# Attention output projection, residual add and second layernorm statistics: split into per-query-tile steps and spread over the head loop

A Trainium2 kernel in raw Bass, reviewed for correctness before it was run.

## The reference

~~~python
import numpy as np
import jax
import jax.numpy as jnp
def _softmax(x, axis=-1):
    return jax.nn.softmax(x, axis=axis)
def _gelu(x):
    return jax.nn.gelu(x, approximate=True)
def _silu(x):
    return jax.nn.silu(x)
def _sigmoid(x):
    return jax.nn.sigmoid(x)
def _layernorm(x, axis=-1, eps=1e-05):
    m = jnp.mean(x, axis=axis, keepdims=True)
    v = jnp.var(x, axis=axis, keepdims=True)
    return (x - m) / jnp.sqrt(v + eps)
def _scatter_add(tgt, idx, src, axis=0):
    return tgt.at[idx].add(src)
def _segment_sum(src, seg, n):
    return jax.ops.segment_sum(src, seg, n)
kernel_name = 'mk_flamingo_gated_d1_seqx_r8_8b3bd0'
def setup_inputs(seed: int=0):
    np.random.seed(seed)
    _w = jnp.asarray
    def _rec_inputs():
        import jax
        import jax.numpy as jnp
        _rk = jax.random.key(seed)
        x = 7.22e-05 + 1 * jax.random.normal(jax.random.fold_in(_rk, 1), (2, 256, 256), jnp.float32)
        _lenS = 256 - jax.random.randint(jax.random.fold_in(_rk, 7), (2,), 0, max(1, 256 // 4) + 1, jnp.int32)
        _lenS2 = 512 - jax.random.randint(jax.random.fold_in(_rk, 8), (2,), 0, max(1, 512 // 4) + 1, jnp.int32)
        _ctx_512P = jax.random.normal(jax.random.fold_in(_rk, 11), (2, 16, 64), jnp.float32)
        _ctx_512c = jax.random.dirichlet(jax.random.fold_in(_rk, 511), 0.3 * jnp.ones((16,), jnp.float32), (2, 512))
        _ctx_512t = jnp.einsum('bsk,bkd->bsd', _ctx_512c, _ctx_512P)
        _ctx_512t = _ctx_512t * jax.lax.rsqrt(jnp.mean(jnp.square(_ctx_512t)) + 1e-12) * 0.953939
        ctx_512 = -0.000514642 + 1.00011 * (_ctx_512t + 0.3 * jax.random.normal(jax.random.fold_in(_rk, 611), (2, 512, 64), jnp.float32))
        _g = jax.random.normal(jax.random.fold_in(_rk, 9001), (2, 1), jnp.float32)
        _g = jnp.sign(_g) * jnp.maximum(jnp.abs(_g), 1.0) + (_g == 0) * 1.0
        g_xattn = _g[0]
        g_ffn = _g[1]
        return (x, ctx_512, g_xattn, g_ffn)
    x, ctx_512, g_xattn, g_ffn = _rec_inputs()
    def _L0_xattn_setup():
        import jax, jax.numpy as jnp
        import numpy as np
        B, S, H, NH, L = (2, 256, 256, 16, 64)
        HD = H // NH
        key = jax.random.key(seed)
        k1, k2, k3, k4, k5 = jax.random.split(key, 5)
        scale = 0.02
        return {'q': jax.random.normal(k1, (B, S, H), dtype=jnp.float32), 'latent_kv': jax.random.normal(k2, (B, S, L), dtype=jnp.float32), 'Wq': jax.random.normal(k3, (H, H), dtype=jnp.float32) * scale, 'Wkv_expand': jax.random.normal(k4, (2 * H, L), dtype=jnp.float32) * scale, 'Wout': jax.random.normal(k5, (H, H), dtype=jnp.float32) * scale}
    _L0_xattn_all = _L0_xattn_setup()
    _L0_xattn_in = {k: v for k, v in _L0_xattn_all.items() if k in ('Wq', 'Wkv_expand', 'Wout')}
    del _L0_xattn_all
    def _L0_ffn_setup():
        import jax, jax.numpy as jnp
        import numpy as np
        TOP_K = 8
        CAPACITY = 128
        key = jax.random.key(seed)
        k1, k2, k3, k4 = jax.random.split(key, 4)
        B, S, H, E, I = (2, 128, 256, 64, 96)
        hidden_states = jax.random.normal(k1, (B, S, H), dtype=jnp.float32)
        router_weight = jax.random.normal(k2, (E, H), dtype=jnp.float32) * 0.02
        gate_up_proj = jax.random.normal(k3, (E, H, 2 * I), dtype=jnp.float32) * 0.02
        down_proj = jax.random.normal(k4, (E, I, H), dtype=jnp.float32) * 0.02
        return {'hidden_states': hidden_states, 'router_weight': router_weight, 'gate_up_proj': gate_up_proj, 'down_proj': down_proj}
    _L0_ffn_all = _L0_ffn_setup()
    _L0_ffn_in = {k: v for k, v in _L0_ffn_all.items() if k in ('router_weight', 'gate_up_proj', 'down_proj')}
    del _L0_ffn_all
    return {'x': x, 'ctx_512': ctx_512, 'g_xattn': g_xattn, 'g_ffn': g_ffn, 'L0_xattn_Wq': _L0_xattn_in['Wq'], 'L0_xattn_Wkv_expand': _L0_xattn_in['Wkv_expand'], 'L0_xattn_Wout': _L0_xattn_in['Wout'], 'L0_ffn_router_weight': _L0_ffn_in['router_weight'], 'L0_ffn_gate_up_proj': _L0_ffn_in['gate_up_proj'], 'L0_ffn_down_proj': _L0_ffn_in['down_proj']}
def reference(x, ctx_512, g_xattn, g_ffn, L0_xattn_Wq, L0_xattn_Wkv_expand, L0_xattn_Wout, L0_ffn_router_weight, L0_ffn_gate_up_proj, L0_ffn_down_proj):
    import jax
    import jax.numpy as jnp
    def _L0_xattn_ref(q, latent_kv, Wq, Wkv_expand, Wout):
        import jax, jax.numpy as jnp
        import numpy as np
        B, S, H, NH, L = (2, 256, 256, 16, 64)
        HD = H // NH
        b, sq, _ = q.shape
        sk = latent_kv.shape[1]
        qp = q @ Wq.T
        kv = latent_kv @ Wkv_expand.T
        k, v = jnp.split(kv, 2, axis=-1)
        qh = qp.reshape(b, sq, NH, HD).transpose(0, 2, 1, 3)
        kh = k.reshape(b, sk, NH, HD).transpose(0, 2, 1, 3)
        vh = v.reshape(b, sk, NH, HD).transpose(0, 2, 1, 3)
        inv_sqrt_d = 1.0 / jnp.sqrt(jnp.float32(HD))
        scores = jnp.einsum('bhqd,bhkd->bhqk', qh, kh) * inv_sqrt_d
        causal = jnp.tril(jnp.ones((sq, sk), dtype=bool))
        scores = jnp.where(causal, scores, jnp.finfo(scores.dtype).min)
        attn = jax.nn.softmax(scores, axis=-1)
        out = jnp.einsum('bhqk,bhkd->bhqd', attn, vh)
        out = out.transpose(0, 2, 1, 3).reshape(b, sq, H)
        return out @ Wout.T
    def _L0_ffn_ref(hidden_states, router_weight, gate_up_proj, down_proj):
        import jax, jax.numpy as jnp
        import numpy as np
        TOP_K = 8
        CAPACITY = 128
        B, S, H = hidden_states.shape
        E = router_weight.shape[0]
        K, C = (TOP_K, CAPACITY)
        x = hidden_states.reshape(-1, H)
        logits = x @ router_weight.T
        probs = jax.nn.softmax(logits, axis=-1)
        topw, topi = jax.lax.top_k(probs, K)
        topw = topw / jnp.sum(topw, axis=-1, keepdims=True)
        flat_e = topi.reshape(-1)
        oh = jax.nn.one_hot(flat_e, E, dtype=jnp.int32)
        pos = jnp.take_along_axis(jnp.cumsum(oh, axis=0), flat_e[:, None], axis=1)[:, 0] - 1
        x_rep = jnp.repeat(x, K, axis=0)
        xe = jnp.zeros((E, C, H), x.dtype).at[flat_e, pos].set(x_rep, mode='drop')
        gu = jnp.einsum('ech,ehf->ecf', xe, gate_up_proj)
        g, u = jnp.split(gu, 2, axis=-1)
        h = jax.nn.silu(g) * u
        ye = jnp.einsum('eci,eih->ech', h, down_proj)
        valid = pos < C
        y_flat = jnp.where(valid[:, None], ye[flat_e, jnp.minimum(pos, C - 1)], 0.0)
        y = jnp.sum(y_flat.reshape(-1, K, H) * topw.reshape(-1, K)[..., None], axis=1)
        return y.reshape(B, S, H)
    x = x + jnp.tanh(g_xattn[0]) * _L0_xattn_ref(_layernorm(x, axis=-1), ctx_512, L0_xattn_Wq, L0_xattn_Wkv_expand, L0_xattn_Wout)
    x = x + jnp.tanh(g_ffn[0]) * _L0_ffn_ref(_layernorm(x, axis=-1), L0_ffn_router_weight, L0_ffn_gate_up_proj, L0_ffn_down_proj)
    return x
_drawn_inputs = setup_inputs
def setup_inputs(seed=0):
    import zlib
    import numpy as np
    out = dict(_drawn_inputs(seed))
    spreads = {}
    factors = {'L0_xattn_Wq': 8.0,
     'L0_xattn_Wkv_expand': 2.689,
     'L0_xattn_Wout': 2.8,
     'L0_ffn_router_weight': 8.0,
     'L0_ffn_gate_up_proj': 8.0,
     'L0_ffn_down_proj': 8.0}
    for name, (base, spread) in spreads.items():
        noise = np.random.default_rng([zlib.crc32(name.encode()), seed]).standard_normal(out[name].shape)
        drawn = base * np.exp(spread * noise) if base else spread * noise
        out[name] = jnp.asarray(drawn.astype(out[name].dtype))
    for name, factor in factors.items():
        out[name] = (out[name] * factor).astype(out[name].dtype)
    return out
~~~

## The kernel before

This version passed the check below.

Parts that the change does not touch are left out, as marked.

~~~python
from contextlib import ExitStack
import concourse.bass as bass
from concourse import mybir
ALU = mybir.AluOpType
ACT = mybir.ActivationFunctionType
AX = mybir.AxisListType
F32 = mybir.dt.float32
BF16 = mybir.dt.bfloat16
F32R = mybir.dt.float32r
U32 = mybir.dt.uint32
P = 128
B, S, H = 2, 256, 256
NH, HD, L = 16, 16, 64
E, I, TOPK, CAP = 64, 96, 8, 128
TILES = B * S // P
QT = S // P
KC = H // P
HP = 32
GROUPS = NH * HD // P
RESERVED = 32
HEADS = B * NH
EPS = 1e-5
BIG = 1e30
WORK = 4352
FAR = 16384
NO_TOKEN = 1024
IDS = 5
XE_RING = Y_RING = 4
UNROLL = 4
LOOKAHEAD = 8
EARLY = 40
CHUNK = 4
SCORES = 4
ROWS = TILES * TOPK
ADDS_FROM = EARLY + 4
TWO_ADDS_FROM = 56
class Expert:
# ... lines 38 to 41 left out
    def plus(self, d):
        return Expert(self.i, self.slot + d)
    def from_(self, first):
        return not self.static or self.e >= first
    def exists(self):
        return not self.static or 0 <= self.e < E
def pipeline(eng, step, before_reserved=lambda: None):
    for s in range(-LOOKAHEAD, UNROLL):
# ... lines 50 to 64 left out
def flamingo_moe(nc, x, ctx_kv, g_xattn, g_ffn, wq, wkv, wout, router, gate_up, down, out):
    with ExitStack() as stack:
        def sb(name, shape, dt=F32):
            return stack.enter_context(nc.sbuf_tensor(name, shape, dt))
        def sem(name):
            return stack.enter_context(nc.semaphore(name))
        bank = [stack.enter_context(nc.psum_tensor(f"bank{i}", [P, 512], F32)) for i in range(8)]
        xn2_dram = nc.dram_tensor("xn2_dram", (TILES * P, H), F32, kind="Internal").ap()
        ye_dram = nc.dram_tensor("ye_dram", (EARLY * CAP, H), F32, kind="Internal").ap()
        gate_w = sb("gate_w", [P, E, KC * 2 * I])
        down_w = sb("down_w", [I, E, H])
        x_sb = sb("x_sb", [P, TILES, H])
        xn = sb("xn", [P, TILES, H])
        ident = sb("ident", [P, P])
# ... lines 79 to 85 left out
        head_rows = sb("head_rows", [P, P // HD])
        tgates = sb("tgates", [P, 2])
        eps = sb("eps", [P, 1])
        stats = sb("stats", [P, TILES, 6])
        mv = sb("mv", [P, TILES, 2])
        std = sb("std", [P, TILES])
        rstd = sb("rstd", [P, TILES])
        rmin = sb("rmin", [P, HEADS, QT])
        rsum = sb("rsum", [P, HEADS, QT])
        rrec = sb("rrec", [P, HEADS, QT])
        place1 = sb("place1", [P, TILES, E])
        slot_token = sb("slot_token", [P, E], U32)
# ... lines 98 to 106 left out
        work = sb("work", [P, WORK])
        def carver(tensor, words):
            used = [0]
            def take(n, dt=F32, parts=P):
                a = tensor[0:parts, used[0]:used[0] + n]
                used[0] += n
                assert used[0] <= words
                return a if dt == F32 else a.bitcast(dt)
            return take
        def carver(tensor, words):
            used = [0]
            def take(n, dt=F32, parts=P):
                a = tensor[0:parts, used[0]:used[0] + n]
                used[0] += n
                assert used[0] <= words
                return a if dt == F32 else a.bitcast(dt)
            return take
        take = carver(gate_w[:, RESERVED:E, :].rearrange("p e n -> p (e n)"), (E - RESERVED) * KC * 2 * I)
        qT = take(GROUPS * B * S).rearrange("p (g t) -> p g t", g=GROUPS)
        kT = take(NH * B * S).rearrange("p (h t) -> p h t", h=NH)
        v_sb = take(TILES * NH * HP).rearrange("p (t h w) -> p t h w", t=TILES, w=HP)
        xnT = take(KC * B * S).rearrange("p (k t) -> p k t", k=KC)
        take = carver(xe[:].rearrange("p r n -> p (r n)"), XE_RING * H)
# ... lines 130 to 135 left out
        wout_sb = take(KC * H).rearrange("p (o i) -> p o i", o=KC)
        wout_pad = take(KC * NH * HP).rearrange("p (o h d) -> p o h d", o=KC, d=HP)
        wkT = take(H, parts=L)
        wvT = take(H, parts=L)
        take(H)
        woT = take(4 * H).rearrange("p (g n) -> p g n", g=4)
        take = carver(work, WORK)
        take(4 * S)
        score = [take(3 * P) for _ in range(SCORES)]
        probT = [take(3 * P) for _ in range(2)]
        take = carver(work, WORK)
        attT = take(4 * S).rearrange("p (g t) -> p g t", g=4)
        xn2T = [take(KC * P).rearrange("p (k t) -> p k t", k=KC) for _ in range(2)]
        take = carver(work, WORK)
# ... lines 150 to 165 left out
        C_EXPERTS = -(-ROWS * H // (KC * 2 * I))
# ... lines 167 to 177 left out
        xn_done, xnT_done = sem("xn_done"), sem("xnT_done")
        std_done, var_done = sem("std_done"), sem("var_done")
        k_mm, v_mm, v_done, q_mm, q_done = sem("k_mm"), sem("v_mm"), sem("v_done"), sem("q_mm"), sem("q_done")
        scored, masked, exped, probs_turned = (sem(n) for n in ("scored", "masked", "exped", "probs_turned"))
        inverted, scaled = sem("inverted"), sem("scaled")
        probT_act, probT_dve, pv_done = (sem(n) for n in ("probT_act", "probT_dve", "pv_done"))
        attT_done, projected, x1_done = (sem(n) for n in ("attT_done", "projected", "x1_done"))
        tanh_done, xn2_done, xn2_stored = sem("tanh_done"), sem("xn2_done"), sem("xn2_stored")
        xn2_turned, xn2T_done, logits_done = sem("xn2_turned"), sem("xn2T_done"), sem("logits_done")
# ... lines 187 to 206 left out
        def _(sp):
            sp.dma_start(x_sb[:], x_tiles).then_inc(x_in, 16)
            sp.dma_start(wkv_sb, wkv.rearrange("(r p) l -> p r l", p=P)).then_inc(wkv_in, 16)
            for b in range(B):
                sp.dma_start(ctx_sb[:, QT * b:QT * b + QT, :],
                             ctx_kv[b, 0:S, :].rearrange("(t p) l -> p t l", p=P)).then_inc(ctx_in, 16)
            sp.dma_start(wq_sb, wq.rearrange("(o p) i -> p o i", p=P)).then_inc(wq_in, 16)
# ... lines 214 to 242 left out
        def _(pool):
# ... lines 244 to 281 left out
            for n in range(HEADS):
                pool.wait_ge(inverted, n + 1)
                for qt, cols in enumerate((slice(0, P), slice(P, 3 * P))):
                    part = score[n % SCORES][:, cols]
                    pool.tensor_scalar(part, part, rrec[:, n, qt:qt + 1], 1.0, ALU.mult, ALU.mult).then_inc(scaled, 1)
            pool.wait_ge(pv_done, HEADS)
            pool.memset(xe[:], 0.0).then_inc(xe_cleared, 1)
# ... lines 289 to 324 left out
            while c < ROWS:
                gather_rows(c)
                c += 1
        @block.tensor
        def _(pe):
            def turn_blocks(pairs, signal):
                for src, d in pairs:
                    k, m = src.shape
                    last = nc.tensor.transpose(d, src, ident[0:k, 0:k])
                last.then_inc(signal, 1)
            pe.wait_ge(ident_built, 2)
# ... lines 336 to 344 left out
            for g in range(GROUPS):
                nc.tensor.matmul(bank[4 + g][:], wkT[:, g * P:g * P + P], ctxT, start=True, stop=True).then_inc(k_mm, 1)
            pe.wait_ge(router_in, 16)
            turn_blocks([(router_sb[:, k * P:k * P + P], bank[3][:, k * E:k * E + E]) for k in range(KC)], turned)
            pe.wait_ge(wqT_done, 1)
            for t in range(TILES):
                last = nc.tensor.matmul(bank[t // 2][:, (t % 2) * H:(t % 2) * H + H], ctxT[:, t * P:t * P + P], wvT,
                                        start=True, stop=True)
                if t % 2:
                    last.then_inc(v_mm, 1)
            pe.wait_ge(xn_done, TILES)
            pe.wait_ge(rT_done, 1)
            for k in range(KC):
                turn_blocks([(xn[:, t, k * P:k * P + P], bank[2 + k][:, t * P:t * P + P])
                             for t in range(TILES)], turned)
            pe.wait_ge(wout_padded, KC)
            pe.wait_ge(v_done, 2)
            for o in range(KC):
                turn_blocks([(wout_pad[:, o, 4 * g:4 * g + 4, :].rearrange("p h d -> p (h d)"),
                              bank[o][:, g * P:g * P + P]) for g in range(4)], turned)
            pe.wait_ge(xnT_done, KC)
            for g in range(GROUPS):
                for k in range(KC):
                    last = nc.tensor.matmul(bank[6 + g][:], wqT[:, k, g * P:g * P + P], xnT[:, k, :],
                                            start=(k == 0), stop=(k == KC - 1))
                last.then_inc(q_mm, 1)
            pe.wait_ge(woT_done, KC)
            pe.wait_ge(k_act, NH // 2)
            pe.wait_ge(k_dve, NH // 2)
            pe.wait_ge(q_done, GROUPS)
            pe.wait_ge(v_padded, 1)
            def scores(n):
                b, h = n // NH, n % NH
                g, j = h // (NH // GROUPS), n % 4
                if n >= 4:
                    pe.wait_ge(masked, 2 * (n - 3))
                nc.tensor.matmul(bank[j][:, 0:P], qT[:, g, b * S:b * S + P], kT[:, h, b * S:b * S + P],
                                 start=True, stop=True)
                nc.tensor.matmul(bank[j][:, P:3 * P], qT[:, g, b * S + P:b * S + S], kT[:, h, b * S:b * S + S],
                                 start=True, stop=True).then_inc(scored, 1)
            def turn_probs(n):
                pe.wait_ge(scaled, 2 * n + 2)
                if n >= 2:
                    pe.wait_ge(probT_act if n % 2 == 0 else probT_dve, (n - 2) // 2 + 1)
                for c in range(3):
                    last = nc.tensor.transpose(bank[4 + n % 2][:, c * P:c * P + P],
                                               score[n % SCORES][:, c * P:c * P + P], ident[:])
                last.then_inc(probs_turned, 1)
            def turn_of(group):
                return group + (group > QT * 2)
            def values(n):
                b, h = n // NH, n % NH
                group, j = n // 4, n % 4
                pe.wait_ge(probT_act if n % 2 == 0 else probT_dve, n // 2 + 1)
                if j == 0:
                    turn = turn_of(group)
                    if turn == 7:
                        pe.wait_ge(x1_done, QT)
                    elif turn >= 2:
                        pe.wait_ge(attT_done, group - 1 if turn < 6 else group)
                o = bank[6 + turn_of(group) % 2]
                rows = slice(HP * j, HP * j + HP)
                pt = probT[n % 2]
                nc.tensor.matmul(o[rows, 0:S], v_sb[:, QT * b, h, :], pt[:, 0:2 * P], start=True, stop=False,
                                 skip_group_check=True)
                nc.tensor.matmul(o[rows, P:S], v_sb[:, QT * b + 1, h, :], pt[:, 2 * P:3 * P], start=False,
                                 stop=True, skip_group_check=True).then_inc(pv_done, 1)
            def project(b):
                pe.wait_ge(attT_done, 4 * (b + 1))
                for qt in range(QT):
                    for g in range(4):
                        last = nc.tensor.matmul(bank[7][:, qt * H:qt * H + H], attT[:, g, qt * P:qt * P + P],
                                                woT[:, g, :], start=(g == 0), stop=(g == 3))
                last.then_inc(projected, 1)
            for i in range(HEADS + 4):
                if i < HEADS:
                    scores(i)
                if 0 <= i - 3 < HEADS:
                    turn_probs(i - 3)
                if i >= 4:
                    values(i - 4)
                if i - 4 == NH + 1:
                    project(0)
            project(1)
            pe.wait_ge(consts, n_consts[0])
            pe.wait_ge(masked, 2 * HEADS)
            for t in range(TILES):
                pe.wait_ge(xn2_done, t + 1)
                turn_blocks([(xn[:, t, k * P:k * P + P], bank[t][:, k * P:k * P + P]) for k in range(KC)],
                            xn2_turned)
            for t in range(TILES):
                pe.wait_ge(xn2T_done, t + 1)
                for k in range(KC):
                    last = nc.tensor.matmul(bank[6][:, t * E:t * E + E], xn2T[t % 2][:, k, :], rT[:, k, :],
                                            start=(k == 0), stop=(k == KC - 1))
                last.then_inc(logits_done, 1)
            pe.wait_ge(selected, 1)
            for t in range(TILES):
                for q in range(t + 1):
                    last = nc.tensor.matmul(bank[7][:, t * E:t * E + E], earlier[:] if q == t else ones[:],
                                            rselb[:, q, :], start=(q == 0), stop=(q == t))
            last.then_inc(counted, 1)
            pe.wait_ge(gate_w_in, 16 * (RESERVED // CHUNK))
            pe.wait_ge(down_w_in, 16 * (E // CHUNK))
            def step(s, late_part):
                a = s.plus(LOOKAHEAD - 1)
                if a.exists():
                    pe.wait_ge(onehot_done, a.e + 1)
                    if a.from_(1):
                        pe.wait_ge(slots_done, a.e)
                    for t in range(TILES):
                        last = nc.tensor.matmul(bank[0][:, 0:IDS], onehot[a.slot % 2][:, t, :],
                                                ids[:, t, bass.ds(a.e, 1), :].rearrange("p a n -> p (a n)"),
                                                start=(t == 0), stop=(t == TILES - 1))
                    last.then_inc(slots_mm, 1)
                a = s.plus(1)
                if a.exists():
                    pe.wait_ge(xe_in[a.slot], a.i * 16 + 16)
                    if a.from_(1):
                        pe.wait_ge(xeT_done, a.e)
                    rows = xe[:, a.slot, :].rearrange("s (p c) -> s c p", c=KC)
                    for c in range(KC):
                        last = nc.tensor.transpose(bank[1][:, c * P:c * P + P], rows[:, c, :], ident[:])
                    last.then_inc(xe_turned, 1)
                a = s
                if a.exists():
                    pe.wait_ge(xeT_done, a.e + 1)
                    if a.from_(2):
                        pe.wait_ge(hid_done, a.e - 1)
                    w = gate_w[:, bass.ds(a.e, 1), :].rearrange("p a n -> p (a n)")
                    for c in range(KC):
                        last = nc.tensor.matmul(bank[3 + a.slot % 2][:, 0:2 * I], xeT[a.slot % 2][:, c, :],
                                                w[:, c * 2 * I:(c + 1) * 2 * I], start=(c == 0), stop=(c == KC - 1))
                    last.then_inc(gu_mm, 1)
                a = s.plus(-3)
                if late_part and a.exists() and a.from_(EARLY):
                    pe.wait_ge(scatter_done, a.e - (EARLY - 1))
                    pe.wait_ge(y_low_done, a.e - (EARLY - 1))
                    first, final = a.static and a.e == EARLY, a.static and a.e == E - 1
                    if first:
                        pe.wait_ge(rows_ready, 1)
                    for t in range(TILES):
                        for part in (y_high, y_low):
                            last = nc.tensor.matmul(bank[6 + t // 2][:, (t % 2) * H:(t % 2) * H + H],
                                                    scatter[:, t * P:t * P + P], part[:],
                                                    start=first and t % 2 == 0 and part is y_high,
                                                    stop=final and part is y_low, skip_group_check=True)
                    last.then_inc(scattered, 1)
                a = s.plus(-2)
                if a.exists():
                    pe.wait_ge(hT_done, a.e + 1)
                    if late_part and a.from_(EARLY + 1):
                        pe.wait_ge(y_low_done, a.e - EARLY)
                    elif a.from_(1):
                        pe.wait_ge(y_done, a.e)
                    w = down_w[:, bass.ds(a.e, 1), :].rearrange("p a n -> p (a n)")
                    nc.tensor.matmul(bank[2][:, 0:H], hT[a.slot % 2], w, start=True, stop=True).then_inc(y_mm, 1)
                a = s.plus(-1)
                if a.exists():
                    pe.wait_ge(hid_done, a.e + 1)
                    if a.from_(1):
                        pe.wait_ge(hT_done, a.e)
                    nc.tensor.transpose(bank[5][0:I, 0:P], hid[a.slot % 2], ident[:]).then_inc(hid_turned, 1)
            pipeline(pe, step, lambda: pe.wait_ge(gate_w_late_in, 16 * ((E - RESERVED) // CHUNK)))
        @block.scalar
        def _(act):
            copy = nc.scalar.copy
            act.wait_ge(turned, 2)
            copy(ctxT, bank[2][0:L, :]).then_inc(ctxT_done, 1)
            act.wait_ge(eps_built, 1)
            act.wait_ge(var_done, 1)
            nc.scalar.activation(std[:], mv[:, :, 1], ACT.Sqrt, bias=eps[:]).then_inc(std_done, 1)
            act.wait_ge(heads_built, 3)
            act.wait_ge(k_mm, 2)
            for h in range(NH // 2, NH):
                nc.scalar.activation(kT[:, h, :], bank[5][:], ACT.Copy,
                                     scale=head_rows[:, h % (P // HD):h % (P // HD) + 1]).then_inc(k_act, 1)
            act.wait_ge(turned, 4)
            copy(rT[:].rearrange("p k n -> p (k n)"), bank[3][:, 0:KC * E]).then_inc(rT_done, 1)
            act.wait_ge(v_mm, 2)
            copy(v_sb[:, QT:2 * QT, :, 0:HD],
                 bank[1][:].rearrange("p (t h d) -> p t h d", t=QT, d=HD)).then_inc(v_done, 1)
            act.wait_ge(turned, 6)
            copy(xnT[:, 1, :], bank[3][:]).then_inc(xnT_done, 1)
            for o in range(KC):
                act.wait_ge(turned, 7 + o)
                copy(woT[:, :, o * P:o * P + P], bank[o][:].rearrange("p (g n) -> p g n", g=4)).then_inc(woT_done, 1)
            act.wait_ge(q_mm, 2)
            copy(qT[:, 1, :], bank[7][:]).then_inc(q_done, 1)
            act.wait_ge(gates_in, 32)
            nc.scalar.activation(tgates[:], gates[:], ACT.Tanh).then_inc(tanh_done, 1)
            for i in range(HEADS + 5):
                if i < HEADS:
                    for qt in range(QT):
                        act.wait_ge(masked, 2 * i + qt + 1)
                        part = score[i % SCORES][:, 0:P] if qt == 0 else score[i % SCORES][:, P:3 * P]
                        nc.scalar.activation(part, part, ACT.Exp, bias=rmin[:, i, qt:qt + 1], scale=-1.0,
                                             accum_out=rsum[:, i, qt:qt + 1]).then_inc(exped, 1)
                n = i - 3
                if 0 <= n < HEADS and n % 2 == 0:
                    act.wait_ge(probs_turned, n + 1)
                    if n >= 2:
                        act.wait_ge(pv_done, n - 1)
                    copy(probT[0], bank[4][:, 0:3 * P]).then_inc(probT_act, 1)
                if i >= 8 and i % 4 == 0:
                    group = i // 4 - 2
                    act.wait_ge(pv_done, 4 * group + 4)
                    if group >= 4:
                        act.wait_ge(projected, 1)
                    turn = group + (group > QT * 2)
                    copy(attT[:, group % 4, :], bank[6 + turn % 2][:, 0:S]).then_inc(attT_done, 1)
            act.wait_ge(var_done, 2)
            nc.scalar.activation(std[:], mv[:, :, 1], ACT.Sqrt, bias=eps[:]).then_inc(std_done, 1)
            for t in range(TILES):
                act.wait_ge(xn2_turned, t + 1)
                if t >= 2:
                    act.wait_ge(logits_done, t - 1)
                copy(xn2T[t % 2].rearrange("p k t -> p (k t)"), bank[t][:, 0:KC * P]).then_inc(xn2T_done, 1)
            act.wait_ge(shifted, 1)
            nc.scalar.activation(rp, rp, ACT.Exp).then_inc(routed, 1)
            def step(s, late_part):
                a = s
                if a.exists():
                    act.wait_ge(gu_mm, a.e + 1)
                    if a.from_(2):
                        act.wait_ge(hid_done, a.e - 1)
                    nc.scalar.activation(sil[a.slot % 2], bank[3 + a.slot % 2][:, 0:I], ACT.Silu).then_inc(silu_done, 1)
                a = s.plus(-2)
                if a.exists():
                    act.wait_ge(y_mm, a.e + 1)
                    w = slot_weight[:, bass.ds(a.e, 1)]
                    if late_part and a.from_(EARLY):
                        if a.from_(EARLY + 1):
                            act.wait_ge(scattered, a.e - EARLY)
                        nc.scalar.activation(y_high[:], bank[2][:, 0:H], ACT.Copy, scale=w).then_inc(y_high_done, 1)
                    else:
                        if a.from_(Y_RING):
                            act.wait_ge(y_out[a.slot], a.i * 16)
                        nc.scalar.activation(y_sb[a.slot], bank[2][:, 0:H], ACT.Copy, scale=w).then_inc(y_done, 1)
                a = s.plus(-1)
                if a.exists():
                    act.wait_ge(hid_turned, a.e + 1)
                    if a.from_(2):
                        act.wait_ge(y_mm, a.e - 1)
                    copy(hT[a.slot % 2], bank[5][0:I, 0:P]).then_inc(hT_done, 1)
            pipeline(act, step)
        @block.vector
        def _(dve):
            v = nc.vector
            steps = [0]
            def then(ins):
                steps[0] += 1
                ins.then_inc(dve_step, 1)
                dve.wait_ge(dve_step, steps[0])
            dve.wait_ge(x_in, 16)
            for t in range(TILES):
                then(v.bn_stats(stats[:, t, :], x_sb[:, t, :]))
            for t in range(TILES):
                last = v.bn_aggr(mv[:, t, :], stats[:, t, :])
            last.then_inc(var_done, 1)
            dve.wait_ge(turned, 1)
            v.tensor_copy(wkT, bank[1][0:L, 0:H]).then_inc(wkvT_done, 1)
            v.tensor_copy(wvT, bank[1][0:L, H:2 * H]).then_inc(wkvT_done, 1)
            dve.wait_ge(std_done, 1)
            then(v.reciprocal(rstd[:], std[:]))
            for t in range(TILES):
                v.tensor_scalar(xn[:, t, :], x_sb[:, t, :], mv[:, t, 0:1], rstd[:, t:t + 1],
                                ALU.subtract, ALU.mult).then_inc(xn_done, 1)
            dve.wait_ge(turned, 3)
            v.tensor_scalar(wqT.rearrange("p k n -> p (k n)"), bank[0][:], -float(HD) ** -0.5, None,
                            ALU.mult).then_inc(wqT_done, 1)
            dve.wait_ge(heads_built, 3)
            dve.wait_ge(k_mm, 1)
            for h in range(NH // 2):
                v.tensor_scalar(kT[:, h, :], bank[4][:], head_rows[:, h:h + 1], None, ALU.mult).then_inc(k_dve, 1)
            dve.wait_ge(v_mm, 1)
            v.tensor_copy(v_sb[:, 0:QT, :, 0:HD],
                          bank[0][:].rearrange("p (t h d) -> p t h d", t=QT, d=HD)).then_inc(v_done, 1)
            dve.wait_ge(turned, 5)
            v.tensor_copy(xnT[:, 0, :], bank[2][:]).then_inc(xnT_done, 1)
            dve.wait_ge(q_mm, 1)
            v.tensor_copy(qT[:, 0, :], bank[6][:]).then_inc(q_done, 1)
            def mask_scores(n):
                dve.wait_ge(scored, n + 1)
                if n >= SCORES:
                    dve.wait_ge(probs_turned, n - SCORES + 1)
                for qt, cols in enumerate((slice(0, P), slice(P, 3 * P))):
                    v.tensor_tensor_reduce(score[n % SCORES][:, cols], bank[n % 4][:, cols], mask[:, cols], 1.0, BIG,
                                           ALU.add, ALU.min, rmin[:, n, qt:qt + 1]).then_inc(masked, 1)
            def residual(b):
                dve.wait_ge(projected, b + 1)
                for qt in range(QT):
                    t = QT * b + qt
                    v.scalar_tensor_tensor(out=x_sb[:, t, :], in0=bank[7][:, qt * H:qt * H + H],
                                           scalar=tgates[:, 0:1], in1=x_sb[:, t, :],
                                           op0=ALU.mult, op1=ALU.add).then_inc(x1_done, 1)
                for qt in range(QT):
                    t = QT * b + qt
                    dve.wait_ge(x1_done, t + 1)
                    last = v.bn_stats(stats[:, t, :], x_sb[:, t, :])
                then(last)
                for qt in range(QT):
                    t = QT * b + qt
                    last = v.bn_aggr(mv[:, t, :], stats[:, t, :])
                if b == B - 1:
                    last.then_inc(var_done, 1)
            dve.wait_ge(tanh_done, 1)
            dve.wait_ge(consts, n_consts[0])
            for i in range(HEADS + 3):
                if i < HEADS:
                    mask_scores(i)
                n = i - 1
                if 0 <= n < HEADS:
                    dve.wait_ge(exped, 2 * n + 2)
                    v.reciprocal(rrec[:, n, :], rsum[:, n, :]).then_inc(inverted, 1)
                n = i - 3
                if 0 <= n < HEADS and n % 2 == 1:
                    dve.wait_ge(probs_turned, n + 1)
                    if n >= 2:
                        dve.wait_ge(pv_done, n - 1)
                    v.tensor_copy(probT[1], bank[5][:, 0:3 * P]).then_inc(probT_dve, 1)
                if i == NH + 6:
                    residual(0)
            residual(1)
            dve.wait_ge(std_done, 2)
            then(v.reciprocal(rstd[:], std[:]))
            for t in range(TILES):
                v.tensor_scalar(xn[:, t, :], x_sb[:, t, :], mv[:, t, 0:1], rstd[:, t:t + 1],
                                ALU.subtract, ALU.mult).then_inc(xn2_done, 1)
            def over_experts(a):
                return a.unsqueeze(2).broadcast_to([P, TILES, E])
            dve.wait_ge(logits_done, TILES)
            logits = bank[6][:, 0:TILES * E].rearrange("p (t e) -> p t e", t=TILES)
            then(v.tensor_reduce(rstat[:, 0, :], logits, AX.X, ALU.max))
            v.tensor_tensor(rp, logits, over_experts(rstat[:, 0, :]), ALU.subtract).then_inc(shifted, 1)
            dve.wait_ge(routed, 1)
            then(v.tensor_reduce(rstat[:, 1, :], rp, AX.X, ALU.add))
            then(v.reciprocal(rstat[:, 1, :], rstat[:, 1, :]))
            then(v.tensor_tensor(rp, rp, over_experts(rstat[:, 1, :]), ALU.mult))
            for t in range(TILES):
                last = v.max(top[:, t, :], rp[:, t, :])
            then(last)
            for t in range(TILES):
                last = v.match_replace(rp2[:, t, :], top[:, t, :], rp[:, t, :], -1.0)
            then(last)
            v.tensor_scalar(rselb, rp2, 0.0, None, ALU.is_lt).then_inc(selected, 1)
            then(v.tensor_reduce(rstat[:, 2, :], top, AX.X, ALU.add))
            then(v.reciprocal(rstat[:, 2, :], rstat[:, 2, :]))
            then(v.tensor_scalar(rstat[:, 2, :], rstat[:, 2, :], tgates[:, 1:2], None, ALU.mult))
            then(v.tensor_tensor(rp, rp, over_experts(rstat[:, 2, :]), ALU.mult))
            then(v.tensor_copy(ids[:, :, :, 2], rp))
            then(v.tensor_tensor(rrest, rp, ids[:, :, :, 2], ALU.subtract))
            then(v.tensor_copy(ids[:, :, :, 3], rrest))
            v.tensor_tensor(ids[:, :, :, 4], rrest, ids[:, :, :, 3], ALU.subtract)
            dve.wait_ge(counted, 1)
            before = bank[7][:, 0:TILES * E].rearrange("p (t e) -> p t e", t=TILES)
            then(v.scalar_tensor_tensor(out=place1[:], in0=before, scalar=1.0, in1=rselb, op0=ALU.add, op1=ALU.mult))
            def find_rows():
                early = before[:, :, 0:EARLY]
                v.scalar_tensor_tensor(out=valid, in0=early, scalar=float(CAP), in1=rselb[:, :, 0:EARLY],
                                       op0=ALU.is_lt, op1=ALU.mult)
                then(v.scalar_tensor_tensor(out=far, in0=early, scalar=-1.0,
                                            in1=expert_far[:].unsqueeze(1).broadcast_to([P, TILES, EARLY]),
                                            op0=ALU.mult, op1=ALU.add))
                then(v.tensor_tensor(far, far, valid, ALU.mult))
                for t in range(TILES):
                    last = v.max(far8[:, t, :], far[:, t, :])
                then(last)
                v.tensor_scalar(row8[:], far8.rearrange("p t k -> p (t k)"), -1.0, float(FAR),
                                ALU.mult, ALU.add).then_inc(rows_ready, 1)
            def add_rows(c):
                dve.wait_ge(c_in[c.slot], c.i * 16 + 16)
                if c.from_(TILES):
                    dve.wait_ge(added, c.e - (TILES - 1))
                v.tensor_tensor(x_sb[:, c.slot, :], x_sb[:, c.slot, :],
                                c_sb[:, bass.ds(c.e, 1), :].rearrange("p a n -> p (a n)"), ALU.add).then_inc(added, 1)
            def step(s, late_part):
                a = s.plus(LOOKAHEAD)
                if a.exists():
                    if a.from_(2):
                        dve.wait_ge(slots_mm, a.e - 1)
                    for t in range(TILES):
                        last = v.tensor_scalar(onehot[a.slot % 2][:, t, :], slot1[:],
                                               place1[:].rearrange("p t e -> p (t e)")[:, bass.ds(a.e + t * E, 1)],
                                               None, ALU.is_equal)
                    last.then_inc(onehot_done, 1)
                a = s.plus(LOOKAHEAD - 1)
                if a.exists():
                    dve.wait_ge(slots_mm, a.e + 1)
                    v.tensor_scalar(slot_token[:, bass.ds(a.e, 1)], bank[0][:, 0:1], float(NO_TOKEN),
                                    bank[0][:, 1:2], ALU.add, ALU.add)
                    v.tensor_reduce(slot_weight[:, bass.ds(a.e, 1)], bank[0][:, 2:IDS], AX.X,
                                    ALU.add).then_inc(slots_done, 1)
                if s.static and s.e == -2:
                    find_rows()
# ... lines 740 to 747 left out
                if a.exists():
# ... lines 749 to 751 left out
                    v.tensor_tensor(hid[a.slot % 2], sil[a.slot % 2], bank[3 + a.slot % 2][:, I:2 * I],
                                    ALU.mult).then_inc(hid_done, 1)
                a = s.plus(-2)
                if late_part and a.exists() and a.from_(EARLY):
# ... lines 756 to 760 left out
                    v.scalar_tensor_tensor(out=y_low[:], in0=bank[2][:, 0:H], scalar=slot_weight[:, bass.ds(a.e, 1)],
                                           in1=y_high[:].bitcast(F32), op0=ALU.mult,
                                           op1=ALU.subtract).then_inc(y_low_done, 1)
                if s.static and s.e < ADDS_FROM:
                    return
                if late_part:
                    if s.static and s.e >= TWO_ADDS_FROM:
# ... lines 768 to 776 left out
            for t in range(TILES):
                v.tensor_tensor(xn[:, t, :], bank[6 + t // 2][:, (t % 2) * H:(t % 2) * H + H], x_sb[:, t, :],
                                ALU.add).then_inc(out_done, 1)
_INS = ['x', 'ctx_512', 'g_xattn', 'g_ffn', 'L0_xattn_Wq', 'L0_xattn_Wkv_expand', 'L0_xattn_Wout',
        'L0_ffn_router_weight', 'L0_ffn_gate_up_proj', 'L0_ffn_down_proj']
_OUTS = [((B, S, H), 'float32')]
def kernel(**inputs):
# ... lines 784 to 789 left out
    for name in _INS:
        a = _np.ascontiguousarray(inputs[name])
        arrays[f"in_{name}_dram"] = a
        args.append(nc.dram_tensor(f"in_{name}_dram", a.shape, _mybir.dt.from_np(a.dtype), kind="ExternalInput").ap())
    for i, (shape, dtype) in enumerate(_OUTS):
        dt = _mybir.dt.from_np(_np.dtype(dtype))
        args.append(nc.dram_tensor(f"out_{i}_dram", shape, dt, kind="ExternalOutput").ap())
    flamingo_moe(nc, *args)
    r = _run(nc, [arrays], core_ids=[0])
    got = tuple(r.results[0][f"out_{i}_dram"] for i in range(len(_OUTS)))
    return got[0]
~~~

## The change

The output projection of each batch is issued one 128-row query tile at a time, so that for batch 0 the two halves fall into two consecutive trips of the TensorE head loop instead of one burst. VectorE likewise takes the residual add and the layernorm statistics of batch 0 one token tile per trip, over four trips. `projected` now counts query tiles rather than batches, and its waiters ask for `QT` per batch. The aim is shorter stalls in the score, softmax and value pipeline with the same arithmetic.

~~~diff
--- before.py
+++ after.py
@@ -408,25 +408,27 @@
                 nc.tensor.matmul(o[rows, 0:S], v_sb[:, QT * b, h, :], pt[:, 0:2 * P], start=True, stop=False,
                                  skip_group_check=True)
                 nc.tensor.matmul(o[rows, P:S], v_sb[:, QT * b + 1, h, :], pt[:, 2 * P:3 * P], start=False,
                                  stop=True, skip_group_check=True).then_inc(pv_done, 1)
-            def project(b):
+            def project(b, qt):
                 pe.wait_ge(attT_done, 4 * (b + 1))
-                for qt in range(QT):
-                    for g in range(4):
-                        last = nc.tensor.matmul(bank[7][:, qt * H:qt * H + H], attT[:, g, qt * P:qt * P + P],
-                                                woT[:, g, :], start=(g == 0), stop=(g == 3))
+                for g in range(4):
+                    last = nc.tensor.matmul(bank[7][:, qt * H:qt * H + H], attT[:, g, qt * P:qt * P + P],
+                                            woT[:, g, :], start=(g == 0), stop=(g == 3))
                 last.then_inc(projected, 1)
             for i in range(HEADS + 4):
                 if i < HEADS:
                     scores(i)
                 if 0 <= i - 3 < HEADS:
                     turn_probs(i - 3)
                 if i >= 4:
                     values(i - 4)
-                if i - 4 == NH + 1:
-                    project(0)
-            project(1)
+                if i == NH + 5:
+                    project(0, 0)
+                if i == NH + 6:
+                    project(0, 1)
+            for qt in range(QT):
+                project(1, qt)
             pe.wait_ge(consts, n_consts[0])
             pe.wait_ge(masked, 2 * HEADS)
             for t in range(TILES):
                 pe.wait_ge(xn2_done, t + 1)
@@ -549,9 +551,9 @@
                 if i >= 8 and i % 4 == 0:
                     group = i // 4 - 2
                     act.wait_ge(pv_done, 4 * group + 4)
                     if group >= 4:
-                        act.wait_ge(projected, 1)
+                        act.wait_ge(projected, QT)
                     turn = group + (group > QT * 2)
                     copy(attT[:, group % 4, :], bank[6 + turn % 2][:, 0:S]).then_inc(attT_done, 1)
             act.wait_ge(var_done, 2)
             nc.scalar.activation(std[:], mv[:, :, 1], ACT.Sqrt, bias=eps[:]).then_inc(std_done, 1)
@@ -630,25 +632,19 @@
                     dve.wait_ge(probs_turned, n - SCORES + 1)
                 for qt, cols in enumerate((slice(0, P), slice(P, 3 * P))):
                     v.tensor_tensor_reduce(score[n % SCORES][:, cols], bank[n % 4][:, cols], mask[:, cols], 1.0, BIG,
                                            ALU.add, ALU.min, rmin[:, n, qt:qt + 1]).then_inc(masked, 1)
-            def residual(b):
-                dve.wait_ge(projected, b + 1)
-                for qt in range(QT):
-                    t = QT * b + qt
-                    v.scalar_tensor_tensor(out=x_sb[:, t, :], in0=bank[7][:, qt * H:qt * H + H],
-                                           scalar=tgates[:, 0:1], in1=x_sb[:, t, :],
-                                           op0=ALU.mult, op1=ALU.add).then_inc(x1_done, 1)
-                for qt in range(QT):
-                    t = QT * b + qt
-                    dve.wait_ge(x1_done, t + 1)
-                    last = v.bn_stats(stats[:, t, :], x_sb[:, t, :])
-                then(last)
-                for qt in range(QT):
-                    t = QT * b + qt
-                    last = v.bn_aggr(mv[:, t, :], stats[:, t, :])
-                if b == B - 1:
-                    last.then_inc(var_done, 1)
+            def residual(t):
+                b, qt = t // QT, t % QT
+                if qt == 0:
+                    dve.wait_ge(projected, QT * b + QT)
+                v.scalar_tensor_tensor(out=x_sb[:, t, :], in0=bank[7][:, qt * H:qt * H + H],
+                                       scalar=tgates[:, 0:1], in1=x_sb[:, t, :],
+                                       op0=ALU.mult, op1=ALU.add).then_inc(x1_done, 1)
+            def statistics(t):
+                dve.wait_ge(x1_done, t + 1)
+                then(v.bn_stats(stats[:, t, :], x_sb[:, t, :]))
+                return v.bn_aggr(mv[:, t, :], stats[:, t, :])
             dve.wait_ge(tanh_done, 1)
             dve.wait_ge(consts, n_consts[0])
             for i in range(HEADS + 3):
                 if i < HEADS:
@@ -662,11 +658,17 @@
                     dve.wait_ge(probs_turned, n + 1)
                     if n >= 2:
                         dve.wait_ge(pv_done, n - 1)
                     v.tensor_copy(probT[1], bank[5][:, 0:3 * P]).then_inc(probT_dve, 1)
-                if i == NH + 6:
-                    residual(0)
-            residual(1)
+                if i in (NH + 7, NH + 8):
+                    residual(i - (NH + 7))
+                if i in (NH + 9, NH + 10):
+                    statistics(i - (NH + 9))
+            for t in range(QT, TILES):
+                residual(t)
+            for t in range(QT, TILES):
+                last = statistics(t)
+            last.then_inc(var_done, 1)
             dve.wait_ge(std_done, 2)
             then(v.reciprocal(rstd[:], std[:]))
             for t in range(TILES):
                 v.tensor_scalar(xn[:, t, :], x_sb[:, t, :], mv[:, t, 0:1], rstd[:, t:t + 1],
~~~

## The check

The check is the build for the chip, then a run in the instruction-level simulator with its race detector on. The run must end, and the outputs must be finite and agree with the reference within bounds. The ways it can end:

A. it passes
B. a data race: two accesses to the same memory (SBUF, PSUM or DRAM) that nothing orders, a PSUM bank conflict among them
C. a semaphore race: a wait that different increments can meet, or an increment or clear that is not ordered with a wait and can change what the wait sees
D. deadlock or hang: instructions wait on each other for ever, whether the build finds the cycle, the simulator stops, or the run times out
E. NaN or inf turns up in an output or on the way
F. wrong values: finite, but they differ from the reference by more than the check allows
G. a read of memory that was never written or still holds another tile's data, or an access out of bounds
H. the build refuses the kernel: no space, an operand or instruction that the hardware rules do not allow, or a check of the builder such as low-precision accumulation
I. the chip stops the program with an error

## The review, before the run

**Counts on `projected`.** `project(b, qt)` increments once per call: (0,0) makes 1, (0,1) makes 2, and the two calls after the loop make 3 and 4. ScalarE waits for `QT` = 2 before groups 4 and up overwrite `attT`, so both halves of batch 0 have finished reading it. `residual(t)` waits for `QT * b + QT`, which is 2 for t=0 and 4 for t=2. Tiles 1 and 3 skip the wait but follow tiles 0 and 2 on the same in-order queue. No visible waiter still uses the old per-batch count.

**Bank 7.** `turn_of` gives groups 0..7 the turns 0,1,2,3,4,6,7,8, so bank 7 holds groups 1 and 3, then `project(0, ·)`, then group 6, then `project(1, ·)`.
- Group 3 to project: `pe.wait_ge(attT_done, 4 * (b + 1))` covers the ScalarE read.
- Between `project(0, 0)` at i=21 and `project(0, 1)` at i=22, TensorE issues `scores(22)` on bank 2, `turn_probs(19)` on bank 5 and `values(18)` on bank 6. None touches bank 7.
- The second half's `start=True` clears written-bits over the whole bank. The first half has already accumulated all four g, and no later matmul adds to it, so its data stands.
- VectorE reads the first half only once `projected` is 2, so it never reads bank 7 while TensorE writes the other columns. A wait of 1 would have been a bank conflict.
- Project to group 6: `values(24)` at i=28 waits `x1_done` >= `QT`, given by `residual(1)` on VectorE trip 24.
- Group 6 to `project(1, ·)`: the wait for `attT_done` >= 8 covers group 6's evacuation.

**Deadlock.** VectorE trip 23 waits for `projected` 2, from the end of TensorE trip 22.
- `scores(22)` needs `masked` 38, from `mask_scores(18)`.
- `turn_probs(19)` needs `scaled` 40, which traces back to the reciprocal on VectorE trip 20. It also needs `probT_dve` 9, from trip 20.
- `values(18)` needs `probT_act` 10, from ScalarE trip 21.
- `project(0, 0)` needs ScalarE trip 20.

None of these needs VectorE trip 23. In addition, `mask_scores(23)` already waits for `scored` 24, which is issued after `project(0, 1)`.

ScalarE trip 24 waits for `pv_done` 20 (TensorE trip 23) and `projected` 2 (trip 22). `values(20)` on TensorE trip 24 waits for `attT_done` 5, from ScalarE trip 24. That needs only `scores(24)`, issued earlier in the same TensorE trip, through `mask_scores(24)`. On VectorE trip 24 the `probT[1]` copy for n=21 needs `turn_probs(21)`, which precedes `values(20)`. There is no cycle. After the loop, `project(1, ·)` needs group 7's copy on ScalarE trip 36, which exists because that loop runs to `HEADS + 5`.

**Statistics.** Trips 23 and 24 run `residual(0)` and `residual(1)`; trips 25 and 26 run `statistics(0)` and `statistics(1)`. `HEADS + 3` is 35, so all are reached.
- `dve.wait_ge(x1_done, t + 1)` orders the residual write before `bn_stats`.
- `then(...)` orders `bn_stats` before `bn_aggr`, now per tile. The Python step counter stays in issue order.
- Tiles 0..2 get no increment on `bn_aggr`. The increment on tile 3's `bn_aggr` follows them in the in-order VectorE queue, the same idiom as the first layernorm.
- `var_done` ends at 2 and ScalarE waits for 2.
- Rewriting `mv` and `stats` follows the first `std_done` wait and the first use of `mv`.

**Other buffers.** `attT`, by the visible sizes, takes the first 1024 words of `work`, which the score-phase carve leaves free with `take(4 * S)`. The operands of `woT` are unchanged. `x_sb` tiles are touched only by VectorE here. Shapes, column slices and dtypes match the old code, and the arithmetic is the same.

**Least trust.** The GpSimd and DMA sections are partly omitted. A wait there on `projected` with value 2 would now mean only batch 0. All visible waiters were converted, and `x1_done` keeps its meaning.

Chances: A 94%, B 2%, C 0.5%, D 1.5%, E 0.3%, F 0.7%, G 0.3%, H 0.5%, I 0.2%.

Forecast: A

## The result

The version passed the check.

## Which parts matter

Each of these was run through the same check:

- the change without its part at lines 553 to 553 (from `act.wait_ge(projected, 1)`) of the kernel before: passed the check

## Why

The change spreads batch 0's projection over two TensorE trips and its residual and statistics over four VectorE trips, and rescales one counter. It holds because every consumer still sits behind both halves of a projection, through `projected` or through engine order.

**The counter.** `project(b, qt)` increments `projected` once per call. The counter reaches 1 at the end of TensorE trip 21, 2 at the end of trip 22, and 4 after the loop. `dve.wait_ge(projected, QT * b + QT)` asks for 2 before tile 0 and 4 before tile 2. Tiles 1 and 3 follow on the same VectorE queue.

The damaging slip would have been the old threshold `b + 1` in `residual`. For batch 1 it gives 2, already met since trip 22. VectorE could then read bank 7 while it still held group 6's attention output, or while `project(1, 0)` was writing it. Not run.

**`attT` reuse on ScalarE.** `project(0, 1)` reads `attT` groups 0 to 3, and group 4's copy overwrites index 0. The change raised the wait to `act.wait_ge(projected, QT)`. The run that kept `act.wait_ge(projected, 1)` passed, so this raise is not needed for the check.

Reading the code shows why. The same branch first runs `act.wait_ge(pv_done, 4 * group + 4)`, which is 20 for group 4. The twentieth increment comes from `values(19)` on TensorE trip 23, after `project(0, 1)` on trip 22. The Trainium skill's page "TensorE: Matmul & The Clock Gate" states that matmuls start and finish in program order, so 20 implies that the second half has finished reading. If `project(0, 1)` were moved to just behind `values(19)` in trip 23, that cover would go. Not run.

**Bank 7.** From group 3 to batch 1's projection, four users follow one another: group 3, batch 0's projection, group 6, batch 1's projection.
- `pe.wait_ge(attT_done, 4 * (b + 1))` puts both evacuations before the projections.
- Between the halves, TensorE runs `scores(22)` on bank 2, `turn_probs(19)` on bank 5 and `values(18)` on bank 6.
- The second half's `start=(g == 0)` clears written-bits for the whole bank but leaves data, by the skill's PSUM page. The first half has already done all four `g`, so nothing more is added to it.
- Interleaving the two halves by `g` would have broken this: the first half's next matmul would overwrite its sum. Not run.

**The delayed residual.** `values(24)` on TensorE trip 28 runs `pe.wait_ge(x1_done, QT)`. VectorE supplies the second increment in `residual(1)` on trip 24. If `statistics(1)` is moved behind it too, there is room up to trip 28, because the latest things VectorE waits for ahead of that point, `scores(28)` and `turn_probs(25)`, are issued earlier in that TensorE trip than `values(24)`.

At trip 29 it would hang. In code order, TensorE's `values(24)` on trip 28 comes before `scores(29)` on trip 29. VectorE's `mask_scores(29)` would come before the moved residual. TensorE would wait for the residual, and VectorE for `scored` 30. Not run.

**Statistics.** `dve.wait_ge(x1_done, t + 1)` orders the residual before `bn_stats`, and `then(...)` orders `bn_stats` before `bn_aggr`. Only tile 3's `bn_aggr` raises `var_done`, last of the four on the VectorE queue, so the second `Sqrt` sees all four tiles.

**Not settled.** Only the ScalarE threshold was tested alone. Whether the spreading shortens the run is not shown, nor is the part of GpSimd and the DMA queues that is left out.

## On a chip

By the Trainium skill's PSUM page, two engines in one bank and quadrant at once raise an error on the chip and can corrupt data; by the code, the residual reads bank 7 only after both halves of that batch's projection, and group 6 waits for `x1_done` before it writes the bank, so no such overlap is expected there. No chip run is shown, and nothing shown tells whether the spread steps save time.

## The review in hindsight

The forecast was right. The deciding steps were the count of `projected` (1, 2, then 4, against waits of 2 and 4) and the trip-by-trip check that nothing VectorE trip 23 waits for depends on that trip.

One statement claims more than the code supports. "A wait of 1 would have been a bank conflict" does not hold for batch 0. On VectorE trip 23, `mask_scores(23)` runs before `residual(0)` and waits for `scored` 24. That increment comes from TensorE trip 23, after `project(0, 1)` on trip 22. The review writes exactly this in its deadlock section and does not carry it back. A statement of that kind does hold after the loop: a wait of 3 before tile 2 would leave `project(1, 1)` free to write the bank.

The line "ScalarE waits for `QT` = 2 ... so both halves of batch 0 have finished reading it" is right, but it does not say that an earlier wait on the same engine already gives this. The run with the old value 1 passed, and the review's own line, "`pv_done` 20 (TensorE trip 23) and `projected` 2 (trip 22)", holds the two numbers that make the raise redundant.

## What to carry to other kernels

When one signalling step is split into several, list every wait on that semaphore and work out its new threshold, above all for the later batches, where an old value may already be met. Before calling a threshold necessary, check what the same engine has already waited for: here `pv_done` 20 already covered the `projected` wait, and the run with the old value passed. When two accumulation groups that both begin with a start share a PSUM bank and quadrant, confirm that one has finished before the next starts, since a start clears the written-bits of the whole bank in every quadrant it writes.
